# A change to a kernel

A Trainium2 kernel in raw Bass. Each change is traced through the code before it is run; then its result is given, and at the end why.

## The inputs

From the reference program:

~~~python
kernel_name = 'mk_xattn_ffn_d2_seqx_r8_5f4de2'
~~~

The reference program's inputs, by name, type and shape:

~~~text
x: float32 [4, 512, 128]
ctx_1024: float32 [4, 77, 128]
L0_xattn_w_sim: float32 [384]
L0_xattn_b_sim: float32 [1]
L0_xattn_W_qv: float32 [512, 128]
L0_xattn_b_qv: float32 [128]
L0_ffn_Wqkv: float32 [6, 128, 3072]
L0_ffn_q_scale: float32 [6, 64]
L0_ffn_k_scale: float32 [6, 64]
L0_ffn_Wo: float32 [6, 1024, 128]
L0_ffn_ln_g: float32 [6, 128]
L0_ffn_ln_b: float32 [6, 128]
L0_ffn_W1: float32 [6, 128, 682]
L0_ffn_b1: float32 [6, 682]
L0_ffn_W2: float32 [6, 341, 128]
L0_ffn_b2: float32 [6, 128]
L1_xattn_Wq: float32 [128, 128]
L1_xattn_Wkv: float32 [16, 128]
L1_xattn_Wc: float32 [128, 128]
L1_ffn_centroids: float32 [8, 128]
L1_ffn_ln_g: float32 [8, 128]
L1_ffn_ln_b: float32 [8, 128]
L1_ffn_w1: float32 [8, 128, 512]
L1_ffn_b1: float32 [8, 512]
L1_ffn_w2: float32 [8, 512, 128]
L1_ffn_b2: float32 [8, 128]
~~~

## The kernel

This version passes the check below. Parts that the changes do not touch are left out, as marked.

~~~python
from contextlib import ExitStack
import numpy as np
import concourse.bass as bass
from concourse import mybir
fp32 = mybir.dt.float32
bf16 = mybir.dt.bfloat16
u32 = mybir.dt.uint32
ALU = mybir.AluOpType
ACT = mybir.ActivationFunctionType
AX = mybir.AxisListType
P = 128
B = 4
TILES = 4
NT = B * TILES
SEQ = TILES * P
CTX = 77
EPS = 1e-5
LAYERS = 6
HEADS = 16
DH = 64
PAIRS = HEADS // 2
WIN = 32
INNER = HEADS * DH
KEYS = WIN + P
HID = 341
HCH = 3
HREST = HID - 2 * P
MASKED = -1e30
XHEADS = 16
XDH = 8
EXPERTS = 8
FF = 512
FCH = FF // P
C_IDENT = 0
C_ONES = C_IDENT + P
C_ROW0 = C_ONES + P
C_BAND = C_ROW0 + P
C_IOTA = C_BAND + 2 * KEYS
C_HEADS = C_IOTA + 80
C_ROPE = C_HEADS + XHEADS
C_ALL = C_ROPE + TILES * 4 * DH
# ... lines 42 to 46 left out
    back = (np.arange(P)[:, None] + WIN) - np.arange(KEYS)[None, :]
# ... lines 48 to 67 left out
class Memory:
    def __init__(self, nc, ctx, part):
        self.nc, self.ctx, self.part, self.sems = nc, ctx, part, []
    def sb(self, name, shape, dt=fp32):
        return self.ctx.enter_context(self.nc.sbuf_tensor(f"{self.part}_{name}", shape, dt))
    def bank(self, name):
        return self.ctx.enter_context(self.nc.psum_tensor(f"{self.part}_bank_{name}", [P, 512], fp32))
    def sem(self, name):
        s = self.ctx.enter_context(self.nc.semaphore(f"{self.part}_{name}"))
        self.sems.append(s)
        return s
    def clear_sems(self):
        numbers = [s.num for s in self.sems]
        with self.nc.Block() as block:
            @block.gpsimd
            def _(pool):
                pool.sem_clear(range(min(numbers), max(numbers) + 1))
def wait(eng, sem, value):
    if isinstance(value, int) and value <= 0:
        return
    eng.wait_ge(sem, value)
def apart(eng):
    eng.nop(nofuse=True)
def cols(a, start, n):
    return a[:, bass.ds(start, n)]
def split(a, inner):
    return a.rearrange("p (a b) -> p a b", b=inner)
def repeat_mid(a, n):
    return a.rearrange("p (o c) -> p o c", o=1).to_broadcast([a.shape[0], n, a.shape[1]])
def repeat_last(a, n):
    return a.rearrange("p (h o) -> p h o", o=1).to_broadcast([a.shape[0], a.shape[1], n])
def cross_attention(nc, const, X, XS, ctx_h, w_sim, b_sim, W_qv, b_qv, x_h, const_h):
    with ExitStack() as es:
# ... lines 101 to 110 left out
        st = m.sb("stats", [P, TILES, 6])
# ... lines 112 to 129 left out
        pT = m.sb("probs_t", [CTX, SEQ])
# ... lines 131 to 142 left out
        stats, rstd, normed, eT_full, eT_done = [m.sem(n) for n in ("stats_", "rstd_", "normed_", "nt_full", "nt_done")]
# ... lines 144 to 149 left out
        y_full, x_done, xs_stats, stats2, rstd2, xs_done = [
            m.sem(n) for n in ("y_full", "x_done", "xs_stats", "stats2_", "rstd2_", "xs_done")]
        ident = const[:, C_IDENT:C_IDENT + P]
        ones = const[:, C_ONES:C_ONES + P]
        NW = 6
        with nc.Block() as block:
            @block.sync
            def _(sp):
                sp.dma_start(split(xv, P), x_h.rearrange("b (t p) d -> p (b t) d", p=P)).then_inc(x_in, 16)
                sp.dma_start(const[:, :], const_h).then_inc(const_in, 16)
                for k in range(3):
                    sp.dma_start(w3[:, k:k + 1], w_sim[k * P:(k + 1) * P].rearrange("(p o) -> p o", o=1)).then_inc(w_in, 16)
                sp.dma_start(bsim[:, :], b_sim.rearrange("(p o) -> p o", o=1)).then_inc(w_in, 16)
                sp.dma_start(split(wqv[:, :], P), W_qv.rearrange("(k p) n -> p k n", p=P)).then_inc(w_in, 16)
                sp.dma_start(bqv[:, :], b_qv.rearrange("(o p) -> o p", o=1)).then_inc(w_in, 16)
                with sp.Fori(0, B) as b:
                    sp.wait_ge(h_full, b)
                    sp.dma_start(cb[:, :], ctx_h[bass.ds(b, 1), :, :].rearrange("o j d -> (o j) d")).then_inc(ctx_in, 16)
# ... lines 168 to 222 left out
                    def step(k):
                        dve.wait_ge(dve_own, b * own + k)
# ... lines 225 to 291 left out
            def _(pe):
                pe.wait_ge(const_in, 16)
                pe.wait_ge(w_in, 16 * NW)
                with pe.Fori(0, B) as b:
# ... lines 296 to 330 left out
                    pe.wait_ge(ehT_done, b)
                    nc.tensor.matmul(bk_h[:, :], cb[:, :], pT[:, :], start=True, stop=True).then_inc(h_full, 1)
                    pe.wait_ge(weff_done, b + 1)
                    pe.wait_ge(hT_done, b + 1)
# ... lines 335 to 339 left out
                        nc.tensor.matmul(bk_y[:, tok], hT[:, tok], wqv[:, P:2 * P], start=False, stop=False)
                        nc.tensor.matmul(bk_y[:, tok], ehT[:, tok], wqv[:, 2 * P:3 * P], start=False, stop=False)
                        last = nc.tensor.matmul(bk_y[:, tok], ones[0:1, :], bqv[:, :], start=False, stop=True)
                    last.then_inc(y_full, 1)
        m.clear_sems()
def turn_steps():
    steps = []
    for t in range(TILES):
        ahead = (0, t + 1) if t + 1 < TILES else (1, 0)
        behind = (0, t - 1) if t > 0 else (-1, TILES - 1)
        last_pairs = {0: [("probs_t", *behind, 7), ("pv", *behind, 6)],
                      1: [("probs_t", 0, t, 0), ("pv", *behind, 7)]}
        extra = {
            0: [("table", *ahead, 0), ("project", *ahead, 0), ("project", *ahead, 1)],
            1: [("rope", *ahead, 0), ("project", *ahead, 2), ("project", *ahead, 3)],
            2: [("rope", *ahead, 1), ("out_t", *behind, 0), ("out_t", *behind, 1)],
            3: [("project", *ahead, 4), ("out", *behind, 0)],
            4: [("project", *ahead, 5), ("shift", *behind, 0)],
            5: [("heads_t", *ahead, 0), ("heads_t", *ahead, 1), ("back", *behind, 0)],
            6: [("norm", *behind, 0), ("heads_t", *ahead, 2), ("norm_t", *behind, 0)],
            7: [("up", *behind, 0), ("heads_t", *ahead, 3)],
        }
        if t == 1:
            extra[0].append(("gelu", -1, 0, 0))
            for k in range(TILES):
                extra[2 * k // 2 + 1 if k < 3 else 5] += [("gate", -1, k, 0), ("down", -1, k, 0)]
        if t == 2:
            extra[4].append(("stage", 1, 0, 0))
        if t == 3:
            extra[0].insert(0, ("stage_t", 1, 0, 0))
        for p in range(PAIRS):
            steps.append(("scores", 0, t, p))
            steps += last_pairs.get(p, [("probs_t", 0, t, p - 1), ("pv", 0, t, p - 2)])
            steps += extra[p]
    return steps
TURN = turn_steps()
LEAD_IN = [("stage", 1, 0, 0), ("stage_t", 1, 0, 0)] + [s for s in TURN if s[1] == 1 and s[0] not in ("stage", "stage_t")]
FIRST = [s for s in TURN if s[1] >= 0]
LEAD_OUT = [s for s in TURN if s[1] < 0]
TURNS = LAYERS * B
BANK_STEPS = {
    "proj0": lambda s: (s[0] == "project" and s[3] % 2 == 0) or s[0] == "up",
    "proj1": lambda s: (s[0] == "project" and s[3] % 2 == 1) or s[0] == "up",
    "turned": lambda s: s[0] in ("stage_t", "heads_t", "out_t", "shift", "back", "norm_t", "gate"),
    "sum": lambda s: s[0] in ("out", "down"),
}
def bank_before(part, k, bank):
    uses = BANK_STEPS[bank]
    for j in range(k - 1, -1, -1):
        if uses(part[j]):
            return part[j], 0
    earlier = {id(LEAD_IN): [], id(FIRST): LEAD_IN, id(TURN): TURN, id(LEAD_OUT): TURN}[id(part)]
    for s in reversed(earlier):
        if uses(s):
            return s, 1
    return None
W_QKV = 0
W_O = 3 * INNER
W_UP = W_O + PAIRS * P
W_DOWN = W_UP + 2 * HID
W_ALL = W_DOWN + HCH * P
def windowed_layers(nc, const, XS, Wqkv, q_scale, k_scale, Wo, ln_g, ln_b, W1, b1, W2, b2):
    with ExitStack() as es:
        m = Memory(nc, es, "b")
        xs = XS[:, :]
        wts = m.sb("weights", [P, 2 * W_ALL])
        b1b = m.sb("b1", [P, 2 * 2 * HID])
        b2b = m.sb("b2", [P, 2 * P])
        qk_scale = m.sb("qk_scale", [P, LAYERS * 2 * DH])
        lng = m.sb("ln_g", [P, LAYERS])
        lnb = m.sb("ln_b", [P, LAYERS])
        band = m.sb("band", [P, 2 * KEYS], bf16)
        identb = m.sb("ident", [P, P], bf16)
        mhalf = m.sb("minus_half", [P, HEADS])
        rope = m.sb("rope", [P, 2, 4, DH])
# ... lines 415 to 422 left out
        turned = m.sb("rotated", [P, 2, INNER])
        qT = m.sb("q_t", [P, 2, PAIRS, 2, P])
        kT = m.sb("k_t", [P, PAIRS, WIN + SEQ])
        V = m.sb("v", [P, TILES, HEADS, DH + 1])
        nmax = m.sb("neg_max", [P, 2, 2])
        LEFT = 3 * WIN
        probs = m.sb("probs", [P, 2, 2, LEFT + KEYS])
        pT = m.sb("probs_t", [P, 2, 2 * P + 2 * WIN])
        rsum = m.sb("inv_sum", [P, 2, 4])
        O = m.sb("attended", [P, INNER])
        OT = m.sb("attended_t", [P, PAIRS * P])
        x1 = m.sb("x1", [P, SEQ])
        x1b = m.sb("x1_b2", [P, SEQ])
        x1T = m.sb("x1_t", [P, SEQ + 1])
        xb = m.sb("shifted", [P, P])
        st = m.sb("stats", [P, 6])
        mv = m.sb("mean_var", [P, 2])
        ve = m.sb("var_eps", [P, 1])
        rstd = m.sb("rstd", [P, 1])
        xn = m.sb("normed", [P, P])
        xnT = m.sb("normed_t", [P, P])
        gate = m.sb("gate", [P, TILES, HID])
        lin = m.sb("linear", [P, TILES, HID])
        hid = m.sb("hidden", [P, 2, HID])
        hidT = m.sb("hidden_t", [P, HCH * P])
        bk_proj = [m.bank("proj0"), m.bank("proj1")]
        bk_turn = m.bank("turned")
# ... lines 450 to 452 left out
        bk_sum = m.bank("sum")
# ... lines 454 to 463 left out
         pt_full, pt_done, pv_done, o_done, out_t_full, out_t_done, out_full, x1_done, x1b_done, shift_full,
         shift_done, back_full, back_done, mv_done, rstd_done, xn_done, norm_t_full, norm_t_done, up_full,
         up_done, gelu_done, hid_done, gate_full, gate_done, down_full, xs_done) = (s[n] for n in names)
        ident = const[:, C_IDENT:C_IDENT + P]
        NW = 7
        NC = 4
        DONE_AHEAD = 12
        def emptied(step, turn):
            kind, d, t, k = step
            j = turn + d
            u = 4 * j + t
            return {
                "project": lambda: [(rope_mul, 4 * u + k + 1)] if k < 4 else [(v_done, 2 * u + k - 3)],
                "up": lambda: [(up_done, u + 1)],
                "stage_t": lambda: [(stage_t_done, j + 1)],
                "heads_t": lambda: [(heads_t_done, 4 * u + k + 1)],
                "out_t": lambda: [(out_t_done, 2 * u + k + 1)],
                "shift": lambda: [(shift_done, u + 1)],
                "back": lambda: [(back_done, u + 1)],
                "norm_t": lambda: [(norm_t_done, u + 1)],
                "gate": lambda: [(gate_done, u + 1)],
                "out": lambda: [(x1_done, u + 1)],
                "down": lambda: [(xs_done, DONE_AHEAD + u + 1)],
            }[kind]()
        def parts(eng):
            yield LEAD_IN, -1
            yield FIRST, 0
            with eng.Fori(1, TURNS) as i:
                yield TURN, i
            yield LEAD_OUT, TURNS
        def layer_of(j):
            return j // B
        def slot_of(j):
            return (j // B) % 2
        def tile_at(j, t):
            return (j % B) * SEQ + t * P
        with nc.Block() as block:
            @block.sync
            def _(sp):
# ... lines 503 to 506 left out
                with nc.allow_non_contiguous_dma(reason="one column per layer"):
                    sp.dma_start(lng[:, :], ln_g.rearrange("l p -> p l")).then_inc(const_in, 16)
                    sp.dma_start(lnb[:, :], ln_b.rearrange("l p -> p l")).then_inc(const_in, 16)
                def load(l, to):
                    def src(a):
                        return a[bass.ds(l, 1)]
                    def dst(buf, width, start, n):
                        return cols(buf, to * width + start, n)
                    sp.dma_start(dst(wts, W_ALL, W_QKV, 3 * INNER), src(Wqkv).rearrange("o p n -> (o p) n")).then_inc(w_in, 16)
                    sp.dma_start(split(dst(wts, W_ALL, W_O, PAIRS * P), P),
                                 src(Wo).rearrange("o (k p) n -> (o p) k n", p=P)).then_inc(w_in, 16)
# ... lines 518 to 531 left out
            def _(pool):
# ... lines 533 to 540 left out
                def table(i, d, t, k):
                    j = i + d
                    u = 4 * j + t
                    wait(pool, rope_mul, 4 * (u - 1))
                    base = split(const[:, C_ROPE + t * 4 * DH:C_ROPE + (t + 1) * 4 * DH], DH)
                    apart(pool)
                    for qk in range(2):
                        sc = cols(qk_scale, (layer_of(j) % LAYERS) * 2 * DH + qk * DH, DH)
                        last = nc.gpsimd.tensor_tensor(out=rope[:, t % 2, 2 * qk:2 * qk + 2, :],
                                                       in0=base[:, 2 * qk:2 * qk + 2, :],
                                                       in1=repeat_mid(sc, 2), op=ALU.mult)
                    last.then_inc(table_done, 1)
                def stage(i, d, t, k):
                    j = i + d
                    wait(pool, xs_done, 4 * (j - 1) + 4)
                    wait(pool, stage_t_full, j)
                    nc.gpsimd.tensor_copy(xin[:, :], cols(xs, (j % B) * SEQ, SEQ)).then_inc(staged, 1)
                def rotate(i, d, t, k):
                    u = 4 * (i + d) + t
# ... lines 560 to 569 left out
                    apart(pool)
                    nc.gpsimd.tensor_scalar(ssc[:, k, :], ss[:, k, :], 1e-24, None, ALU.max).then_inc(pool_own, 1)
                    pool.wait_ge(pool_own, 3 * (2 * u + k) + 2)
                    nc.gpsimd.tensor_tensor(out=rn[:, k, :], in0=ssc[:, k, :], in1=mhalf[:, :], op=ALU.pow).then_inc(pool_own, 1)
                    pool.wait_ge(pool_own, 3 * (2 * u + k) + 3)
                    tk = split(turned[:, k, :], DH)
                    nc.gpsimd.tensor_tensor(out=tk, in0=tk, in1=repeat_last(rn[:, k, :], DH), op=ALU.mult).then_inc(rope_done, 1)
                def add_b2(i, d, t, k):
                    j = i + d
                    u = 4 * j + t
                    pool.wait_ge(x1_done, u + 1)
                    wait(pool, xs_done, DONE_AHEAD + 4 * (j - 1) + t + 1)
                    apart(pool)
                    nc.gpsimd.tensor_tensor(out=x1b[:, t * P:(t + 1) * P], in0=x1[:, t * P:(t + 1) * P],
                                            in1=cols(b2b, slot_of(j) * P, P), op=ALU.add).then_inc(x1b_done, 1)
                rs_own = m.sem("rstd_own")
                def inv_std(i, d, t, k):
                    u = 4 * (i + d) + t
                    pool.wait_ge(mv_done, u + 1)
                    apart(pool)
                    nc.gpsimd.tensor_scalar(ve[:, :], mv[:, 1:2], EPS, None, ALU.add).then_inc(rs_own, 1)
                    pool.wait_ge(rs_own, u + 1)
                    wait(pool, xn_done, u)
                    nc.gpsimd.tensor_tensor(out=rstd[:, :], in0=ve[:, :], in1=mhalf[:, 0:1], op=ALU.pow).then_inc(rstd_done, 1)
                work = {"table": table, "stage": stage, "rope": rotate, "out": add_b2, "back": inv_std}
                for part, i in parts(pool):
# ... lines 596 to 599 left out
            def _(act):
                act.wait_ge(pool_set, 7)
                act.wait_ge(b_set, 2)
                def stage_t(i, d, t, k):
                    j = i + d
                    act.wait_ge(stage_t_full, j + 1)
                    wait(act, proj_full, 24 * j)
                    nc.scalar.activation(xT[0:P // 2, 0:SEQ], bk_turn[0:P // 2, :], ACT.Copy)
                    nc.scalar.activation(xT[P // 2:P, 1:SEQ + 1], bk_turn[P // 2:P, :], ACT.Copy).then_inc(stage_t_done, 1)
                def project(i, d, t, c):
                    j = i + d
                    u = 4 * j + t
                    act.wait_ge(proj_full, 6 * u + c + 1)
                    if c < 4:
                        wait(act, ss_done, 2 * (u - 1) + c // 2 + 1)
                        nc.scalar.activation(squares[:, c // 2, (c % 2) * 512:(c % 2) * 512 + 512],
                                             bk_proj[c % 2][:, :], ACT.Square).then_inc(sq_done, 1)
                    else:
                        wait(act, pv_done, 32 * (j - 1) + min(8 * (t + 2), 32))
                        nc.scalar.activation(V[:, t, (c - 4) * 8:(c - 3) * 8, 0:DH], split(bk_proj[c % 2][:, :], DH),
                                             ACT.Copy).then_inc(v_done, 1)
                def heads_t(i, d, t, k):
                    j = i + d
                    u = 4 * j + t
# ... lines 624 to 634 left out
                def exponent(i, d, t, p):
                    g = 8 * (4 * (i + d) + t) + p
                    lo = 0 if t else WIN
                    act.wait_ge(s_max, g + 1)
                    wait(act, pt_full, g - 1)
                    for h in range(2):
                        last = nc.scalar.activation(probs[:, p % 2, h, LEFT + lo:LEFT + KEYS],
                                                    bk_s[p % 2][:, h * KEYS + lo:(h + 1) * KEYS], ACT.Exp,
                                                    bias=nmax[:, p % 2, h:h + 1])
                    last.then_inc(s_exp, 1)
                def probs_t(i, d, t, p):
                    g = 8 * (4 * (i + d) + t) + p
                    n = 2 * P + 2 * WIN if t else 2 * P
                    act.wait_ge(pt_full, g + 1)
                    wait(act, pv_done, g - 1)
                    nc.scalar.activation(pT[:, p % 2, 0:n], bk_pT[:, 0:n], ACT.Copy).then_inc(pt_done, 1)
                def out_t(i, d, t, k):
                    u = 4 * (i + d) + t
                    act.wait_ge(out_t_full, 2 * u + k + 1)
                    wait(act, out_full, u)
                    nc.scalar.activation(OT[:, k * 512:(k + 1) * 512], bk_turn[:, :], ACT.Copy).then_inc(out_t_done, 1)
                def shift(i, d, t, k):
                    u = 4 * (i + d) + t
                    act.wait_ge(shift_full, u + 1)
                    wait(act, back_full, u)
                    nc.scalar.activation(x1T[0:P // 2, t * P:(t + 1) * P], bk_turn[0:P // 2, 0:P], ACT.Copy)
                    nc.scalar.activation(x1T[P // 2:P, t * P + 1:(t + 1) * P + 1], bk_turn[P // 2:P, 0:P],
                                         ACT.Copy).then_inc(shift_done, 1)
                def back(i, d, t, k):
                    u = 4 * (i + d) + t
                    act.wait_ge(back_full, u + 1)
                    wait(act, xn_done, u)
                    nc.scalar.activation(xb[:, :], bk_turn[:, 0:P], ACT.Copy).then_inc(back_done, 1)
                def gelu(i, d, t, k):
                    j = i + d
                    act.wait_ge(up_done, 4 * j + 4)
                    nc.scalar.activation(gate[:, :, :], gate[:, :, :], ACT.Gelu).then_inc(gelu_done, 1)
                def gate_t(i, d, t, k):
                    u = 4 * (i + d) + t
                    act.wait_ge(gate_full, u + 1)
                    wait(act, down_full, u)
                    nc.scalar.activation(hidT[:, 0:2 * P], bk_turn[:, 0:2 * P], ACT.Copy)
                    nc.scalar.activation(hidT[0:HREST, 2 * P:3 * P], bk_turn[0:HREST, 2 * P:3 * P],
                                         ACT.Copy).then_inc(gate_done, 1)
# ... lines 679 to 683 left out
                            work[kind](i, d, t, k)
            @block.vector
            def _(dve):
                nc.vector.tensor_copy(band[:, :], const[:, C_BAND:C_BAND + 2 * KEYS]).then_inc(b_set, 1)
                nc.vector.tensor_copy(identb[:, :], ident).then_inc(b_set, 1)
                nc.vector.memset(nmax[:, :, :], 0.0).then_inc(xs_done, DONE_AHEAD)
                dve.wait_ge(pool_set, 7)
                dve.wait_ge(b_set, 2)
                dve.wait_ge(const_in, 16 * NC)
                dve.wait_ge(xs_done, DONE_AHEAD)
                rsum_own, bn_own = m.sem("rsum_own"), m.sem("bn_own")
                def project(i, d, t, c):
                    if c >= 4:
                        return
                    u = 4 * (i + d) + t
                    k = c // 2
                    dve.wait_ge(proj_full, 6 * u + c + 1)
                    dve.wait_ge(sq_done, 4 * u + c + 1)
                    dve.wait_ge(table_done, u + 1)
                    wait(dve, rope_done, 2 * (u - 1) + k + 1)
                    at = slice((c % 2) * 512, (c % 2) * 512 + 512)
                    a = split(bk_proj[c % 2][:, :], DH)
                    nc.vector.tensor_tensor(split(plain[:, k, at], DH), a, repeat_mid(rope[:, t % 2, 2 * k, :], 8), ALU.mult)
                    nc.vector.tensor_tensor(split(moved[:, k, at], DH), a, repeat_mid(rope[:, t % 2, 2 * k + 1, :], 8),
                                            ALU.mult).then_inc(rope_mul, 1)
                def norms(i, d, t, k):
                    u = 4 * (i + d) + t
                    dve.wait_ge(sq_done, 4 * u + 2 * k + 2)
                    wait(dve, rope_done, 2 * (u - 1) + k + 1)
                    nc.vector.tensor_reduce(ss[:, k, :], split(squares[:, k, :], DH), AX.X, ALU.add).then_inc(ss_done, 1)
                def row_max(i, d, t, p):
                    g = 8 * (4 * (i + d) + t) + p
                    lo = 0 if t else WIN
                    dve.wait_ge(s_full, g + 1)
                    wait(dve, s_exp, g - 1)
                    nc.vector.tensor_reduce(nmax[:, p % 2, :], split(bk_s[p % 2][:, 0:2 * KEYS], KEYS)[:, :, lo:KEYS],
                                            AX.X, ALU.max, negate=True).then_inc(s_max, 1)
                def attended(i, d, t, p):
                    if p % 2 == 0:
# ... lines 723 to 725 left out
                    G = 4 * u + q
                    o = bk_o[:, 0:4 * (DH + 1)].rearrange("p (h c) -> p h c", c=DH + 1)
                    dve.wait_ge(pv_done, 8 * u + p + 1)
                    wait(dve, o_done, G)
                    nc.vector.reciprocal(rsum[:, q % 2, :], o[:, :, DH]).then_inc(rsum_own, 1)
                    dve.wait_ge(rsum_own, G + 1)
                    wait(dve, out_t_full, 2 * (u - 1) + q // 2 + 1)
                    nc.vector.tensor_tensor(split(O[:, q * 256:(q + 1) * 256], DH), o[:, :, 0:DH],
                                            repeat_last(rsum[:, q % 2, :], DH), ALU.mult).then_inc(o_done, 1)
                def residual(i, d, t, k):
                    j = i + d
                    u = 4 * j + t
                    dve.wait_ge(out_full, u + 1)
                    wait(dve, x1b_done, 4 * (j - 1) + t + 1)
                    wait(dve, xs_done, DONE_AHEAD + 4 * (j - 4) + t + 1)
                    wait(dve, shift_full, 4 * (j - 1) + t + 1)
                    nc.vector.tensor_tensor(x1[:, t * P:(t + 1) * P], bk_sum[:, 0:P], cols(xs, tile_at(j, t), P),
                                            ALU.add).then_inc(x1_done, 1)
                def stats(i, d, t, k):
                    u = 4 * (i + d) + t
                    dve.wait_ge(back_done, u + 1)
                    wait(dve, mv_done, u)
                    nc.vector.bn_stats(st[:, :], xb[:, :]).then_inc(bn_own, 1)
                    dve.wait_ge(bn_own, u + 1)
                    wait(dve, rstd_done, u)
                    wait(dve, xn_done, u)
                    apart(dve)
                    nc.vector.bn_aggr(mv[:, :], st[:, :]).then_inc(mv_done, 1)
                def normalise(i, d, t, k):
                    u = 4 * (i + d) + t
                    dve.wait_ge(rstd_done, u + 1)
                    wait(dve, norm_t_full, u)
                    nc.vector.tensor_scalar(xn[:, :], xb[:, :], mv[:, 0:1], rstd[:, :], ALU.subtract, ALU.mult).then_inc(xn_done, 1)
                def norm_t(i, d, t, k):
                    j = i + d
                    u = 4 * j + t
                    l = layer_of(j)
                    dve.wait_ge(norm_t_full, u + 1)
                    wait(dve, up_full, u)
                    nc.vector.tensor_scalar(xnT[:, :], bk_turn[:, 0:P], cols(lng, l, 1), cols(lnb, l, 1),
                                            ALU.mult, ALU.add).then_inc(norm_t_done, 1)
                def up(i, d, t, k):
                    j = i + d
                    u = 4 * j + t
                    at = slot_of(j) * 2 * HID
                    dve.wait_ge(up_full, u + 1)
                    wait(dve, hid_done, 4 * (j - 1) + t + 1)
                    nc.vector.tensor_tensor(lin[:, t, :], bk_proj[0][:, 0:HID], cols(b1b, at, HID), ALU.add)
                    nc.vector.tensor_tensor(gate[:, t, :], bk_proj[1][:, 0:HID], cols(b1b, at + HID, HID),
                                            ALU.add).then_inc(up_done, 1)
                def hidden(i, d, t, k):
                    j = i + d
                    u = 4 * j + t
                    dve.wait_ge(gelu_done, j + 1)
                    wait(dve, gate_full, u)
                    nc.vector.tensor_tensor(hid[:, t % 2, :], lin[:, t, :], gate[:, t, :], ALU.mult).then_inc(hid_done, 1)
                def down(i, d, t, k):
                    j = i + d
                    u = 4 * j + t
                    dve.wait_ge(down_full, u + 1)
                    dve.wait_ge(x1b_done, u + 1)
                    dve.wait_ge(staged, j + 1)
                    nc.vector.tensor_tensor(cols(xs, tile_at(j, t), P), bk_sum[:, 0:P], x1b[:, t * P:(t + 1) * P],
                                            ALU.add).then_inc(xs_done, 1)
                work = {"project": project, "rope": norms, "scores": row_max, "pv": attended, "out": residual,
                        "back": stats, "norm": normalise, "norm_t": norm_t, "up": up, "gate": hidden, "down": down}
                for part, i in parts(dve):
                    for kind, d, t, k in part:
                        if kind in work:
                            work[kind](i, d, t, k)
            @block.tensor
            def _(pe):
                pe.wait_ge(pool_set, 7)
                pe.wait_ge(b_set, 2)
                def stage_t(i, d, t, k):
                    pe.wait_ge(staged, i + d + 1)
                    for n in range(TILES):
                        last = nc.tensor.transpose(bk_turn[:, n * P:(n + 1) * P], xin[:, n * P:(n + 1) * P], ident)
                    last.then_inc(stage_t_full, 1)
                def project(i, d, t, c):
                    j = i + d
                    if c == 0:
                        pe.wait_ge(stage_t_done, j + 1)
                        pe.wait_ge(w_in, (layer_of(j) + 1) * NW * 16)
                    nc.tensor.matmul(bk_proj[c % 2][:, :], xT[:, t * P:(t + 1) * P],
                                     cols(wts, slot_of(j) * W_ALL + W_QKV + c * 512, 512),
                                     start=True, stop=True).then_inc(proj_full, 1)
                def heads_t(i, d, t, k):
                    u = 4 * (i + d) + t
                    pe.wait_ge(rope_done, 2 * u + k // 2 + 1)
                    for n in range(4):
                        at = ((k % 2) * 4 + n) * P
                        last = nc.tensor.transpose(bk_turn[:, n * P:(n + 1) * P], turned[:, k // 2, at:at + P], ident)
                    last.then_inc(heads_t_full, 1)
# ... lines 820 to 833 left out
                def probs_t(i, d, t, p):
                    g = 8 * (4 * (i + d) + t) + p
                    pe.wait_ge(s_exp, g + 1)
                    wait(pe, pt_done, g)
                    for h in range(2):
                        last = nc.tensor.transpose(bk_pT[:, h * P:(h + 1) * P], probs[:, p % 2, h, LEFT + WIN:LEFT + KEYS], ident)
                    if t:
                        for h in range(2):
                            last = nc.tensor.transpose(bk_pT[:, 2 * P + h * WIN:2 * P + (h + 1) * WIN],
                                                       probs[0:WIN, p % 2, h, 0:P], ident[0:WIN, 0:WIN])
                    last.then_inc(pt_full, 1)
                def pv(i, d, t, p):
                    u = 4 * (i + d) + t
                    g = 8 * u + p
# ... lines 848 to 860 left out
                    last.then_inc(pv_done, 1)
                def out_t(i, d, t, k):
                    u = 4 * (i + d) + t
                    pe.wait_ge(o_done, 4 * u + 2 * k + 2)
                    for n in range(4):
                        at = (k * 4 + n) * P
                        last = nc.tensor.transpose(bk_turn[:, n * P:(n + 1) * P], O[:, at:at + P], ident)
                    last.then_inc(out_t_full, 1)
                def out(i, d, t, k):
                    j = i + d
                    pe.wait_ge(out_t_done, 2 * (4 * j + t) + 2)
                    for n in range(PAIRS):
                        last = nc.tensor.matmul(bk_sum[:, 0:P], OT[:, n * P:(n + 1) * P],
                                                cols(wts, slot_of(j) * W_ALL + W_O + n * P, P),
                                                start=(n == 0), stop=(n == PAIRS - 1))
                    last.then_inc(out_full, 1)
                def shift(i, d, t, k):
                    pe.wait_ge(x1_done, 4 * (i + d) + t + 1)
                    nc.tensor.transpose(bk_turn[:, 0:P], x1[:, t * P:(t + 1) * P], ident).then_inc(shift_full, 1)
                def back(i, d, t, k):
                    pe.wait_ge(shift_done, 4 * (i + d) + t + 1)
                    nc.tensor.transpose(bk_turn[:, 0:P], x1T[:, t * P:(t + 1) * P], ident).then_inc(back_full, 1)
                def norm_t(i, d, t, k):
                    pe.wait_ge(xn_done, 4 * (i + d) + t + 1)
                    nc.tensor.transpose(bk_turn[:, 0:P], xn[:, :], ident).then_inc(norm_t_full, 1)
                def up(i, d, t, k):
                    j = i + d
                    pe.wait_ge(norm_t_done, 4 * j + t + 1)
                    for n in range(2):
                        last = nc.tensor.matmul(bk_proj[n][:, 0:HID], xnT[:, :],
                                                cols(wts, slot_of(j) * W_ALL + W_UP + n * HID, HID), start=True, stop=True)
                    last.then_inc(up_full, 1)
                def gate_t(i, d, t, k):
                    pe.wait_ge(hid_done, 4 * (i + d) + t + 1)
                    for n in range(HCH):
                        w = min(P, HID - n * P)
                        last = nc.tensor.transpose(bk_turn[0:w, n * P:(n + 1) * P], hid[:, t % 2, n * P:n * P + w], ident)
                    last.then_inc(gate_full, 1)
                def down(i, d, t, k):
                    j = i + d
                    pe.wait_ge(gate_done, 4 * j + t + 1)
                    for n in range(HCH):
                        w = min(P, HID - n * P)
                        last = nc.tensor.matmul(bk_sum[:, 0:P], hidT[0:w, n * P:(n + 1) * P],
                                                wts[0:w, bass.ds(slot_of(j) * W_ALL + W_DOWN + n * P, P)],
                                                start=(n == 0), stop=(n == HCH - 1))
                    last.then_inc(down_full, 1)
# ... lines 908 to 920 left out
def gathered_attention(nc, const, X, XS, ctx_h, Wq, Wkv, Wc):
    with ExitStack() as es:
# ... lines 923 to 933 left out
        st = m.sb("stats", [P, TILES, 6])
# ... lines 935 to 959 left out
        pT = m.sb("probs_t", [CTX, 4, 512])
# ... lines 961 to 966 left out
        GROUPS = [(0, 6), (6, 6), (12, 4)]
# ... lines 968 to 976 left out
        ident = const[:, C_IDENT:C_IDENT + P]
# ... lines 978 to 981 left out
            def _(sp):
                sp.dma_start(wq[:, :], Wq).then_inc(w_in, 16)
                sp.dma_start(wc[:, :], Wc).then_inc(w_in, 16)
                sp.dma_start(wkv[:, :], Wkv).then_inc(w_in, 16)
                with sp.Fori(0, B) as b:
                    sp.wait_ge(cT_full, b)
                    sp.dma_start(cb[:, :], ctx_h[bass.ds(b, 1), :, :].rearrange("o j d -> (o j) d")).then_inc(ctx_in, 16)
            @block.gpsimd
            def _(pool):
                nc.gpsimd.memset(mhalf[:, :], -0.5).then_inc(half_set, 1)
                pool.wait_ge(half_set, 1)
                with pool.Fori(0, B) as b:
                    pool.wait_ge(stats, b + 1)
                    apart(pool)
                    nc.gpsimd.tensor_scalar(ve[:, :], mv[:, :, 1], EPS, None, ALU.add).then_inc(ve_done, 1)
                    pool.wait_ge(ve_done, b + 1)
                    pool.wait_ge(normed, b)
                    nc.gpsimd.tensor_tensor(out=rs[:, :], in0=ve[:, :], in1=mhalf[:, :], op=ALU.pow).then_inc(rstd, 1)
# ... lines 1000 to 1193 left out
        st = m.sb("stats", [P, TILES, 6])
# ... lines 1195 to 1204 left out
        xn = m.sb("normed", [P, TILES, P])
        xnT = m.sb("normed_t", [P, SEQ])
# ... lines 1207 to 1231 left out
        ident = const[:, C_IDENT:C_IDENT + P]
# ... lines 1233 to 1237 left out
                def _(sp):
                    sp.dma_start(gb[:, :], ln_g).then_inc(w_in, 16)
                    sp.dma_start(bb[:, :], ln_b).then_inc(w_in, 16)
                    sp.dma_start(b2s[:, :], b2).then_inc(w_in, 16)
                    sp.dma_start(cen[:, :], cent).then_inc(w_in, 16)
                    with nc.allow_non_contiguous_dma(reason="one column per chunk of an expert"):
                        sp.dma_start(b1c[:, :], b1.rearrange("e (f p) -> p (e f)", p=P)).then_inc(w_in, 16)
# ... lines 1245 to 1390 left out
                    def load(e, s):
                        sp.dma_start(w1s[:, s, :], w1[bass.ds(e, 1), :, :].rearrange("o p n -> (o p) n")).then_inc(e_in[s], 16)
                        sp.dma_start(w2s[:, s, :, :], w2[bass.ds(e, 1), :, :].rearrange("o (f p) n -> (o p) f n", p=P)).then_inc(e_in[s], 16)
# ... lines 1394 to 1465 left out
def program(nc, a, out_h):
    with ExitStack() as es:
        X = es.enter_context(nc.sbuf_tensor("residual", [P, NT * P], fp32))
        XS = es.enter_context(nc.sbuf_tensor("stream", [P, NT * P], fp32))
        const = es.enter_context(nc.sbuf_tensor("const_tables", [P, C_ALL], fp32))
        cross_attention(nc, const, X, XS, a["ctx_1024"], a["L0_xattn_w_sim"], a["L0_xattn_b_sim"], a["L0_xattn_W_qv"],
                        a["L0_xattn_b_qv"], a["x"], a["constants"])
        windowed_layers(nc, const, XS, *[a["L0_ffn_" + n] for n in
                                         ("Wqkv", "q_scale", "k_scale", "Wo", "ln_g", "ln_b", "W1", "b1", "W2", "b2")])
        gathered_attention(nc, const, X, XS, a["ctx_1024"], a["L1_xattn_Wq"], a["L1_xattn_Wkv"], a["L1_xattn_Wc"])
        mixture(nc, const, X, XS, *[a["L1_ffn_" + n] for n in
                                    ("centroids", "ln_g", "ln_b", "w1", "b1", "w2", "b2")], out_h)
INPUTS = ["x", "ctx_1024", "L0_xattn_w_sim", "L0_xattn_b_sim", "L0_xattn_W_qv", "L0_xattn_b_qv", "L0_ffn_Wqkv",
# ... lines 1479 to 1481 left out
def kernel(**inputs):
    from concourse import bacc
    from concourse.bass_utils import run_bass_kernel_spmd
    nc = bacc.Bacc("TRN2", target_bir_lowering=False, num_devices=1)
    arrays = {n: np.ascontiguousarray(inputs[n]) for n in INPUTS}
    arrays["constants"] = constants()
    aps = {n: nc.dram_tensor(n, v.shape, mybir.dt.from_np(v.dtype), kind="ExternalInput").ap() for n, v in arrays.items()}
    out = nc.dram_tensor("out", (B, SEQ, P), fp32, kind="ExternalOutput").ap()
    program(nc, aps, out)
    r = run_bass_kernel_spmd(nc, [arrays], core_ids=[0])
    return r.results[0]["out"]
~~~

## The check

Each version is built for the chip and then run in the instruction-level simulator with its race detector on. The run must end, and the outputs must be finite and agree with the reference within bounds. A version can fail by a data race, a semaphore race, a deadlock, NaN or inf, wrong values, a read of memory that it has not written, or a refusal by the build. The simulator fills memory that was never written with NaN and refuses most reads of bytes that still belong to an earlier tile. The race detector takes semaphore waits and drains, with what follows from them, as order. Queue order serves between TensorE's matmuls and transposes, except in the row-tile case below; on another engine it does not order a compute instruction's write after an earlier compute instruction's read, whatever the distance. It also counts as data races, when nothing orders them, two engines on one PSUM bank and 32-partition quadrant, reads included; two matmuls from different row tiles of one tiling mode into one bank and quadrant; and two Pool instructions in which different Q7 cores both read or both write the same 16 partitions, the cores being counted from each operand's start partition. A wait on an engine's compute instruction covers its earlier compute instructions. Most reads of SBUF or PSUM bytes last written under another tensor's name are refused, padding included.

## Change 1, to the kernel above

~~~diff
--- before.py
+++ after.py
@@ -343,33 +343,45 @@
                     last.then_inc(y_full, 1)
         m.clear_sems()
 def turn_steps():
+    def tile(t):
+        return t // TILES, t % TILES
     steps = []
     for t in range(TILES):
-        ahead = (0, t + 1) if t + 1 < TILES else (1, 0)
-        behind = (0, t - 1) if t > 0 else (-1, TILES - 1)
-        last_pairs = {0: [("probs_t", *behind, 7), ("pv", *behind, 6)],
-                      1: [("probs_t", 0, t, 0), ("pv", *behind, 7)]}
+        ahead2, ahead, behind, behind2 = [tile(t + n) for n in (2, 1, -1, -2)]
         extra = {
-            0: [("table", *ahead, 0), ("project", *ahead, 0), ("project", *ahead, 1)],
-            1: [("rope", *ahead, 0), ("project", *ahead, 2), ("project", *ahead, 3)],
-            2: [("rope", *ahead, 1), ("out_t", *behind, 0), ("out_t", *behind, 1)],
-            3: [("project", *ahead, 4), ("out", *behind, 0)],
-            4: [("project", *ahead, 5), ("shift", *behind, 0)],
-            5: [("heads_t", *ahead, 0), ("heads_t", *ahead, 1), ("back", *behind, 0)],
-            6: [("norm", *behind, 0), ("heads_t", *ahead, 2), ("norm_t", *behind, 0)],
-            7: [("up", *behind, 0), ("heads_t", *ahead, 3)],
+            0: [("out_t", *behind, 0), ("rope", *ahead, 0), ("project", *ahead, 2)],
+            1: [("project", *ahead, 3)],
+            2: [("out_t", *behind, 1), ("rope", *ahead, 1), ("up", *behind2, 0)],
+            3: [("out", *behind, 0), ("heads_t", *ahead, 0), ("up", *behind2, 1)],
+            4: [("shift", *behind, 0), ("heads_t", *ahead, 1), ("project", *ahead, 4)],
+            5: [("back", *behind, 0), ("project", *ahead, 5), ("table", *ahead2, 0)],
+            6: [("norm", *behind, 0), ("heads_t", *ahead, 2), ("project", *ahead2, 0)],
+            7: [("norm_t", *behind, 0), ("heads_t", *ahead, 3), ("project", *ahead2, 1)],
         }
+        first = {p: [] for p in range(PAIRS)}
         if t == 1:
-            extra[0].append(("gelu", -1, 0, 0))
-            for k in range(TILES):
-                extra[2 * k // 2 + 1 if k < 3 else 5] += [("gate", -1, k, 0), ("down", -1, k, 0)]
+            extra[4].append(("gelu", -1, 0, 0))
+            extra[4].append(("stage", 1, 0, 0))
+            extra[5].append(("hidden", -1, 0, 0))
+            extra[6].append(("hidden", -1, 1, 0))
+            first[7] = [("gate", -1, 0, 0)]
         if t == 2:
-            extra[4].append(("stage", 1, 0, 0))
+            first[0] = [("down", -1, 0, 0)]
+            first[1] = [("gate", -1, 1, 0)]
+            first[2] = [("down", -1, 1, 0)]
+            first[5] = [("stage_t", 1, 0, 0)]
+            extra[3].append(("hidden", -1, 2, 0))
+            extra[4].append(("hidden", -1, 3, 0))
+            first[6] = [("gate", -1, 2, 0)]
+            first[7] = [("down", -1, 2, 0)]
         if t == 3:
-            extra[0].insert(0, ("stage_t", 1, 0, 0))
+            first[1] = [("gate", -1, 3, 0)]
+            first[2] = [("down", -1, 3, 0)]
         for p in range(PAIRS):
             steps.append(("scores", 0, t, p))
-            steps += last_pairs.get(p, [("probs_t", 0, t, p - 1), ("pv", 0, t, p - 2)])
+            steps += first[p]
+            steps.append(("probs_t", 0, t, p - 1) if p >= 1 else ("probs_t", *behind, PAIRS - 1))
+            steps.append(("pv", 0, t, p - 2) if p >= 2 else ("pv", *behind, PAIRS - 2 + p))
             steps += extra[p]
     return steps
 TURN = turn_steps()
@@ -378,10 +390,10 @@
 LEAD_OUT = [s for s in TURN if s[1] < 0]
 TURNS = LAYERS * B
 BANK_STEPS = {
-    "proj0": lambda s: (s[0] == "project" and s[3] % 2 == 0) or s[0] == "up",
-    "proj1": lambda s: (s[0] == "project" and s[3] % 2 == 1) or s[0] == "up",
-    "turned": lambda s: s[0] in ("stage_t", "heads_t", "out_t", "shift", "back", "norm_t", "gate"),
-    "sum": lambda s: s[0] in ("out", "down"),
+    "proj0": lambda s: s[0] in ("project", "up") and s[3] % 2 == 0,
+    "proj1": lambda s: s[0] in ("project", "up") and s[3] % 2 == 1,
+    "turned": lambda s: s[0] in ("stage_t", "heads_t", "out_t", "gate"),
+    "sum": lambda s: s[0] in ("out", "shift", "back", "norm_t", "down"),
 }
 def bank_before(part, k, bank):
     uses = BANK_STEPS[bank]
@@ -432,7 +444,7 @@
         O = m.sb("attended", [P, INNER])
         OT = m.sb("attended_t", [P, PAIRS * P])
         x1 = m.sb("x1", [P, SEQ])
-        x1b = m.sb("x1_b2", [P, SEQ])
+        x1b = m.sb("x1_b2", [P, 2 * SEQ])
         x1T = m.sb("x1_t", [P, SEQ + 1])
         xb = m.sb("shifted", [P, P])
         st = m.sb("stats", [P, 6])
@@ -467,6 +479,7 @@
         ident = const[:, C_IDENT:C_IDENT + P]
         NW = 7
         NC = 4
+        HID_AHEAD = TILES
         DONE_AHEAD = 12
         def emptied(step, turn):
             kind, d, t, k = step
@@ -474,7 +487,7 @@
             u = 4 * j + t
             return {
                 "project": lambda: [(rope_mul, 4 * u + k + 1)] if k < 4 else [(v_done, 2 * u + k - 3)],
-                "up": lambda: [(up_done, u + 1)],
+                "up": lambda: [(up_done, 2 * u + k + 1)],
                 "stage_t": lambda: [(stage_t_done, j + 1)],
                 "heads_t": lambda: [(heads_t_done, 4 * u + k + 1)],
                 "out_t": lambda: [(out_t_done, 2 * u + k + 1)],
@@ -578,9 +591,9 @@
                     j = i + d
                     u = 4 * j + t
                     pool.wait_ge(x1_done, u + 1)
-                    wait(pool, xs_done, DONE_AHEAD + 4 * (j - 1) + t + 1)
+                    wait(pool, xs_done, DONE_AHEAD + 4 * (j - 2) + t + 1)
                     apart(pool)
-                    nc.gpsimd.tensor_tensor(out=x1b[:, t * P:(t + 1) * P], in0=x1[:, t * P:(t + 1) * P],
+                    nc.gpsimd.tensor_tensor(out=cols(x1b, (j % 2) * SEQ + t * P, P), in0=x1[:, t * P:(t + 1) * P],
                                             in1=cols(b2b, slot_of(j) * P, P), op=ALU.add).then_inc(x1b_done, 1)
                 rs_own = m.sem("rstd_own")
                 def inv_std(i, d, t, k):
@@ -657,17 +670,17 @@
                     u = 4 * (i + d) + t
                     act.wait_ge(shift_full, u + 1)
                     wait(act, back_full, u)
-                    nc.scalar.activation(x1T[0:P // 2, t * P:(t + 1) * P], bk_turn[0:P // 2, 0:P], ACT.Copy)
-                    nc.scalar.activation(x1T[P // 2:P, t * P + 1:(t + 1) * P + 1], bk_turn[P // 2:P, 0:P],
+                    nc.scalar.activation(x1T[0:P // 2, t * P:(t + 1) * P], bk_sum[0:P // 2, 0:P], ACT.Copy)
+                    nc.scalar.activation(x1T[P // 2:P, t * P + 1:(t + 1) * P + 1], bk_sum[P // 2:P, 0:P],
                                          ACT.Copy).then_inc(shift_done, 1)
                 def back(i, d, t, k):
                     u = 4 * (i + d) + t
                     act.wait_ge(back_full, u + 1)
                     wait(act, xn_done, u)
-                    nc.scalar.activation(xb[:, :], bk_turn[:, 0:P], ACT.Copy).then_inc(back_done, 1)
+                    nc.scalar.activation(xb[:, :], bk_sum[:, 0:P], ACT.Copy).then_inc(back_done, 1)
                 def gelu(i, d, t, k):
                     j = i + d
-                    act.wait_ge(up_done, 4 * j + 4)
+                    act.wait_ge(up_done, 8 * j + 8)
                     nc.scalar.activation(gate[:, :, :], gate[:, :, :], ACT.Gelu).then_inc(gelu_done, 1)
                 def gate_t(i, d, t, k):
                     u = 4 * (i + d) + t
@@ -687,10 +700,12 @@
                 nc.vector.tensor_copy(band[:, :], const[:, C_BAND:C_BAND + 2 * KEYS]).then_inc(b_set, 1)
                 nc.vector.tensor_copy(identb[:, :], ident).then_inc(b_set, 1)
                 nc.vector.memset(nmax[:, :, :], 0.0).then_inc(xs_done, DONE_AHEAD)
+                nc.vector.memset(rsum[:, :, :], 0.0).then_inc(hid_done, HID_AHEAD)
                 dve.wait_ge(pool_set, 7)
                 dve.wait_ge(b_set, 2)
                 dve.wait_ge(const_in, 16 * NC)
                 dve.wait_ge(xs_done, DONE_AHEAD)
+                dve.wait_ge(hid_done, HID_AHEAD)
                 rsum_own, bn_own = m.sem("rsum_own"), m.sem("bn_own")
                 def project(i, d, t, c):
                     if c >= 4:
@@ -761,18 +776,16 @@
                     u = 4 * j + t
                     l = layer_of(j)
                     dve.wait_ge(norm_t_full, u + 1)
-                    wait(dve, up_full, u)
-                    nc.vector.tensor_scalar(xnT[:, :], bk_turn[:, 0:P], cols(lng, l, 1), cols(lnb, l, 1),
+                    wait(dve, up_full, 2 * u)
+                    nc.vector.tensor_scalar(xnT[:, :], bk_sum[:, 0:P], cols(lng, l, 1), cols(lnb, l, 1),
                                             ALU.mult, ALU.add).then_inc(norm_t_done, 1)
                 def up(i, d, t, k):
                     j = i + d
                     u = 4 * j + t
-                    at = slot_of(j) * 2 * HID
-                    dve.wait_ge(up_full, u + 1)
-                    wait(dve, hid_done, 4 * (j - 1) + t + 1)
-                    nc.vector.tensor_tensor(lin[:, t, :], bk_proj[0][:, 0:HID], cols(b1b, at, HID), ALU.add)
-                    nc.vector.tensor_tensor(gate[:, t, :], bk_proj[1][:, 0:HID], cols(b1b, at + HID, HID),
-                                            ALU.add).then_inc(up_done, 1)
+                    dve.wait_ge(up_full, 2 * u + k + 1)
+                    dve.wait_ge(hid_done, HID_AHEAD + 4 * (j - 1) + t + 1)
+                    nc.vector.tensor_tensor((lin, gate)[k][:, t, :], bk_proj[k][:, 0:HID],
+                                            cols(b1b, slot_of(j) * 2 * HID + k * HID, HID), ALU.add).then_inc(up_done, 1)
                 def hidden(i, d, t, k):
                     j = i + d
                     u = 4 * j + t
@@ -785,10 +798,10 @@
                     dve.wait_ge(down_full, u + 1)
                     dve.wait_ge(x1b_done, u + 1)
                     dve.wait_ge(staged, j + 1)
-                    nc.vector.tensor_tensor(cols(xs, tile_at(j, t), P), bk_sum[:, 0:P], x1b[:, t * P:(t + 1) * P],
+                    nc.vector.tensor_tensor(cols(xs, tile_at(j, t), P), bk_sum[:, 0:P], cols(x1b, (j % 2) * SEQ + t * P, P),
                                             ALU.add).then_inc(xs_done, 1)
                 work = {"project": project, "rope": norms, "scores": row_max, "pv": attended, "out": residual,
-                        "back": stats, "norm": normalise, "norm_t": norm_t, "up": up, "gate": hidden, "down": down}
+                        "back": stats, "norm": normalise, "norm_t": norm_t, "up": up, "hidden": hidden, "down": down}
                 for part, i in parts(dve):
                     for kind, d, t, k in part:
                         if kind in work:
@@ -876,22 +889,20 @@
                     last.then_inc(out_full, 1)
                 def shift(i, d, t, k):
                     pe.wait_ge(x1_done, 4 * (i + d) + t + 1)
-                    nc.tensor.transpose(bk_turn[:, 0:P], x1[:, t * P:(t + 1) * P], ident).then_inc(shift_full, 1)
+                    nc.tensor.transpose(bk_sum[:, 0:P], x1[:, t * P:(t + 1) * P], ident).then_inc(shift_full, 1)
                 def back(i, d, t, k):
                     pe.wait_ge(shift_done, 4 * (i + d) + t + 1)
-                    nc.tensor.transpose(bk_turn[:, 0:P], x1T[:, t * P:(t + 1) * P], ident).then_inc(back_full, 1)
+                    nc.tensor.transpose(bk_sum[:, 0:P], x1T[:, t * P:(t + 1) * P], ident).then_inc(back_full, 1)
                 def norm_t(i, d, t, k):
                     pe.wait_ge(xn_done, 4 * (i + d) + t + 1)
-                    nc.tensor.transpose(bk_turn[:, 0:P], xn[:, :], ident).then_inc(norm_t_full, 1)
+                    nc.tensor.transpose(bk_sum[:, 0:P], xn[:, :], ident).then_inc(norm_t_full, 1)
                 def up(i, d, t, k):
                     j = i + d
                     pe.wait_ge(norm_t_done, 4 * j + t + 1)
-                    for n in range(2):
-                        last = nc.tensor.matmul(bk_proj[n][:, 0:HID], xnT[:, :],
-                                                cols(wts, slot_of(j) * W_ALL + W_UP + n * HID, HID), start=True, stop=True)
-                    last.then_inc(up_full, 1)
+                    nc.tensor.matmul(bk_proj[k][:, 0:HID], xnT[:, :],
+                                     cols(wts, slot_of(j) * W_ALL + W_UP + k * HID, HID), start=True, stop=True).then_inc(up_full, 1)
                 def gate_t(i, d, t, k):
-                    pe.wait_ge(hid_done, 4 * (i + d) + t + 1)
+                    pe.wait_ge(hid_done, HID_AHEAD + 4 * (i + d) + t + 1)
                     for n in range(HCH):
                         w = min(P, HID - n * P)
                         last = nc.tensor.transpose(bk_turn[0:w, n * P:(n + 1) * P], hid[:, t % 2, n * P:n * P + w], ident)
~~~

### Trace

1. The diff in order, without judgement.
   - `turn_steps`: new `tile()` offsets and `extra` order. `up` is split into k=0,1 at `behind2`, `table` and projects 0,1 move to `ahead2`, and `hidden` becomes a step kind. `first[p]` places gate/down/stage_t right after `scores`.
   - `BANK_STEPS`: shift, back and norm_t move from "turned" to "sum"; `up` uses proj[k].
   - `x1b` becomes [P, 2*SEQ], +2 KiB per partition.
   - `HID_AHEAD = 4`; `emptied("up")` counts 2u+k+1.
   - Pool `add_b2`: slot j%2, wait on j-2.
   - ACT shift/back read `bk_sum`; gelu waits 8j+8.
   - DVE: memset of `rsum` raises `hid_done` by 4. `norm_t` reads `bk_sum` and waits `up_full` 2u. `up` works per half. `down` reads x1b slot j%2. The work key "gate" becomes "hidden".
   - PE: shift/back/norm_t write `bk_sum`; `up` is per half; gate waits `HID_AHEAD + ...`.

2. Generated lists. `tile(-1)` = (-1,3), `tile(-2)` = (-1,2), `tile(4)` = (1,0), `tile(5)` = (1,1).
   - LEAD_IN (i=-1) holds stage, stage_t, then table(1,0), project(1,0,0..5) with ropes and heads_t, table(1,1), project(1,1,0) and (1,1,1).
   - FIRST at t=0 starts with scores(0,0,0), then rope(0,1,0), whose projects 0 and 1 LEAD_IN has made. Nothing is skipped or doubled.
   - At the last turn, projects for j=24 run as a surplus. The old list also ran j=24, and the extra two only fill proj0/proj1 and are emptied by `rope_mul`.

3. Rope tables and projections. `table` for u waits `rope_mul` 4(u-1), so tiles through u-2 have left slot t%2. It is issued at p5 of tile u-2, where that count is reachable. DVE project waits `table_done` u+1 and `rope_done` 2(u-1)+k+1, and rotate of the tile before was issued at p0/p2. This closes.

4. x1b. Turn j writes tile 0 at t=1 p3, while turn j-1's down of tile 0 comes at t=2 p0. Two slots separate them, and `xs_done` at DONE_AHEAD+4(j-2)+t+1 guards reuse of a slot. `down` waits `x1b_done` u+1 before reading the same slot. Closed.

5. `up` halves, lin and gate. The first wait on `hid_done` is 4-4+0+1 = 1, met by the memset's 4, and DVE also waits 4 before any `rsum` use. Turn j's up(0) at t=2 waits for hidden(j-1,0), which itself waits for the GELU, so the GELU's whole-gate write is past. gelu's 8j+8 matches two increments for each of four tiles: up(-1,3) lands at t=1 p2/p3, gelu at p4. `norm_t` waits 2u for both uses of the previous xnT. Closed.

6. Bank "sum". Per tile: out p3, shift p4, back p5, norm_t p7, with downs at t=2 p0, p2, p7 and t=3 p2. Each predecessor has a count in `emptied`: x1_done, shift_done, back_done, norm_t_done or xs_done. The ScalarE and VectorE readers are covered if the PE loop waits on these. That loop (908 to 920) is left out, but `bank_before` and `emptied` exist for it. No uncovered predecessor appears.

7. Slot reuse of `hid[:, t % 2, :]`. DVE still has `wait(dve, gate_full, u)`, which asks for the gate transpose of u-1, not only u-2. Does the new order issue those gates in time?
   - hidden(-1,1), at t=1 end of p6, needs 4j+1: gate tile 0, PE t=1 p7 right after scores 7. PE needs hid_done of tile 0 (DVE p5) and the turned bank emptied from heads_t(ahead,2), an ACT step of p6. ACT's exponent 6 needs row_max 6, which DVE did earlier in p6. So DVE stalls and is released.
   - hidden(-1,2), at t=2 p3, needs gate tile 1 at t=2 p1. Released.
   - hidden(-1,3), at t=2 end of p4, needs `gate_full` 4j+3, so gate tile 2, listed as `first[6]` of t=2. DVE must stop at p4 until PE is in p6. This one needs following.

8. Follow that stall at turn i=1, t=2 (j=0, needed `gate_full` = 3).
   - DVE order: row_max 4, shared p4 work, hidden(-1,3), then row_max 5 at p5. While stopped, `s_max` for pair 5 is not given.
   - PE p5: scores 5, stage_t(1), probs_t 4 (s_exp 4 is available, since row_max 4 is done), pv 3, back, project(ahead,5). Then p6: scores 6, gate(-1,2).
   - gate(-1,2) writes `bk_turn`. The last "turned" step before it in the list is stage_t: heads_t 1 is at p4, heads_t 2 only in extra[6], after the gate, and shift/back have left this bank. `emptied` gives `stage_t_done` j+1, for stage_t's j = 2, value 3.
   - `stage_t_done` is raised by ACT in its p5 step. In the list, `steps.append(("scores", 0, t, p))` precedes `steps += first[p]`, so ACT meets exponent(5) before stage_t.
   - exponent(5): `act.wait_ge(s_max, g + 1)` with p=5 needs DVE's row_max 5.

9. Could any edge be absent? ACT's dispatch table is left out, but `exponent` takes p and the scores bank, and the printed call `work[kind](i, d, t, k)` fits "scores". The Trainium skill states that ScalarE and VectorE queues are strict FIFO, so neither ACT nor DVE can step over the blocked instruction. ACT's other wait in stage_t, `proj_full` 24*j, is not the obstacle: PE reaches project(ahead,5) alone, its proj1 predecessor up(behind2,1) being emptied by DVE at p3.
   - The ring is: DVE hidden(3) on PE gate(2); PE gate(2) on ACT stage_t; ACT stage_t behind exponent(5); exponent(5) on DVE row_max(5), behind hidden(3). No other producer raises `s_max`, `stage_t_done` or `gate_full` meanwhile.
   - FIRST drops the d=-1 steps, so turn 0 passes; turn 1 meets it. The old order had each gate followed by its down, with hidden(u) on DVE beside gate(u) on PE, so gate(u-1) always lay behind.

10. Weighing. Arithmetic, double buffering and bank counts hold where printed. The weight-load waits are left out and stay unjudged. The ring in step 8 does not depend on timing and is met at i=1, t=2, before any output. The forecast is that the run stops in a deadlock; the residual doubt is only the unseen dispatch and bank-wait lines.

Verdict before the run: it deadlocks (chance of passing: 6 in 100).

### Result

The version deadlocked.

~~~text
DeadlockException: Deadlock detected!
simulate(): machine quiescent with 6 timeline(s) still parked — deadlock:
  Core 0: DVE waits for PE, PE waits for ACT, ACT waits for DVE.
  The program has branches, so an instruction said to be still to come may never run.
  Core 0: DVE is stuck at I-3214 (TensorTensor, kernel.py:794): b_gate_full (Sem180) is 2 and must be >= 3. PE I-4957 (Matmult, kernel.py:908) adds 1 on each pass of its loop, and PE is stuck in that loop at I-5230; 7 more instructions would add to it.
  Core 0: PE is stuck at I-5230 (RegisterAlu, just before kernel.py:908): b_stage_t_done (Sem145) is 2 and must be >= 3. ACT I-1952 (Activation, kernel.py:621) would add 1, but comes 6 instructions after I-1940, where ACT is stuck.
  Core 0: ACT is stuck at I-1940 (EventSemaphore, just before kernel.py:654): b_s_max (Sem156) is 53 and must be >= 54. DVE I-2631 (TensorReduce, kernel.py:734) adds 1 on each pass of its loop, and DVE is stuck in that loop at I-3214; 31 more instructions would add to it.
  Core 0: SP is stuck at I-7543 (FusedRegOps, just before kernel.py:528): b_xs_done (Sem183) is 14 and must be >= 28. DVE I-3083 (TensorTensor, kernel.py:801) adds 1 on each pass of its loop, and DVE is stuck in that loop at I-3214; 7 more instructions would add to it.
  Core 0: PL is stuck at I-960 (EventSemaphore, just before kernel.py:603): b_mv_done (Sem171) is 5 and must be >= 6. DVE I-2815 (BNStatsAggregate, kernel.py:768) adds 1 on each pass of its loop, and DVE is stuck in that loop at I-3214; 4 more instructions would add to it.
~~~

## Trying a fix

Steps 7 to 9 found this ring. DVE in hidden(-1,3) has b_gate_full 2 of 3, PE before gate(-1,2) has b_stage_t_done 2 of 3, ACT in exponent(5) has b_s_max 53 of 54. hid has two slots, so only gate(u-2) must precede hidden(u): count u-1.

~~~diff
--- before.py
+++ after.py
@@ -791,5 +791,5 @@
                     u = 4 * j + t
                     dve.wait_ge(gelu_done, j + 1)
-                    wait(dve, gate_full, u)
+                    wait(dve, gate_full, u - 1 if t else u)
                     nc.vector.tensor_tensor(hid[:, t % 2, :], lin[:, t, :], gate[:, t, :], ALU.mult).then_inc(hid_done, 1)
                 def down(i, d, t, k):
~~~

hidden(-1,3) then needs gate tile 1, issued at p1, so DVE reaches row_max(5) and ACT reaches stage_t. Tile 0 keeps u, met by the turn before, because u - 1 would be -1 in a register at turn 1. The slot's last reader stays covered. DVE now runs ahead of PE's wait on hid_done, as s_max already does. The left-out bank waits and later turns, never reached before, remain the main risk. Chance of passing: 79 in 100.

The patched version passed the check.

The run confirms that the one changed wait opens the ring and that the later turns finish; it was not run on a chip. It cures the fault: each `hid` slot still waits for its last reader, and no part of the change is given up. Tile 0 keeps one count more than its slot needs, met by the turn before. That a register value of -1 would fail there was not tested. By the printed order, listing `("hidden", -1, 3, 0)` after the gate step of tile 2, for instance in `extra[6]` of t=2, would also open this ring, at the price of a later hidden step (not run).

## Why change 1 failed

The rule comes from the code: a wait that guards a slot has to count the slot's last reader. Counting a later one is harmless only where that reader does not depend on work queued behind the wait, as for tile 0 in the patched version. `wait(dve, gate_full, u)` counted one reader more than two slots call for.

The same wait stood in the kernel before the change, where `gate` was also DVE's hidden step, so gate(u-1) lay earlier in the list.

A chip would hang too: the Trainium skill gives ScalarE and VectorE strict FIFO queues, and the semaphore ring has no way out (not run).

The trace in hindsight. Step 8 decided it, with step 9 closing the ring, and both hold. Recounted: j=2 for stage_t in turn 1; its `proj_full` 48 is 6*7+5+1, the project at t=2 p5, so PE does reach it. Step 7's two earlier stalls do release, and its remark that the wait asks for u-1, "not only u-2", is where the patched version mends the code.

Steps 6, 8 and 9 rest on the left-out PE bank-wait loop and ACT dispatch. The message settles those for the ring: PE stopped before the gate's write and ACT before the exponent. The patched version's pass bears out the bank order of step 6.

To carry over. When a reordering spreads a producer and its consumer across steps on in-order queues, recheck each slot-reuse wait: it should name the slot's last reader, and that reader must be reachable without work queued behind the waiting instruction.
